# A change to a kernel

A Trainium2 kernel in Tile for eight cores. Each change is traced through the code before it is run; then its result is given, and at the end why.

## The inputs

From the reference program:

~~~python
kernel_name = 'mk_prb_d1_jaxref_r4_f2f730'
~~~

The reference program's inputs, by name, type and shape, before any split over the cores:

~~~text
L0_attn_x: bfloat16 [16, 512, 256]
L0_attn_Wq: bfloat16 [256, 256]
L0_attn_Wk: bfloat16 [256, 256]
L0_attn_Wv: bfloat16 [256, 256]
L0_attn_Wo: bfloat16 [256, 256]
L0_ffn_router_w: bfloat16 [32, 256]
L0_ffn_router_bias: bfloat16 [32]
L0_ffn_gate_w: bfloat16 [32, 128, 256]
L0_ffn_up_w: bfloat16 [32, 128, 256]
L0_ffn_down_w: bfloat16 [32, 256, 128]
L0_ffn_sgate_w: bfloat16 [512, 256]
L0_ffn_sup_w: bfloat16 [512, 256]
L0_ffn_sdown_w: bfloat16 [256, 512]
~~~

## The kernel

This version passes the check below. Lines that stand in the diff are not repeated here, as marked.

~~~python
import math
from concourse import mybir, bass
from concourse.libnrt import ArmIdentity, get_dma_mask_from_physical
BF = mybir.dt.bfloat16
F32 = mybir.dt.float32
I32 = mybir.dt.int32
U32 = mybir.dt.uint32
U16 = mybir.dt.uint16
F16 = mybir.dt.float16
A = mybir.ActivationFunctionType
OP = mybir.AluOpType
AX = mybir.AxisListType
GRP = [list(range(8))]
def input_shard_spec():
    return {"L0_attn_x": (("core_a", "core_b", "hbm"), None, None)}
def kernel(tc, ins, outs):
    nc = tc.nc
    out = outs[0]
    x_d = ins["L0_attn_x"][:, :, :].rearrange("b t d -> (b t) d")
    w_d = {k: ins["L0_" + k] for k in ("attn_Wq", "attn_Wk", "attn_Wv", "attn_Wo", "ffn_router_w", "ffn_router_bias",
                                       "ffn_gate_w", "ffn_up_w", "ffn_down_w", "ffn_sgate_w", "ffn_sup_w", "ffn_sdown_w")}
# ... lines 22 to 30 stand in the diff
        nc.scalar.dma_start(out=rw[:], in_=w_d["ffn_router_w"][:, :])
        rb = cp.tile([128, 32], BF, name="rb")
        nc.scalar.dma_start(out=rb[:], in_=w_d["ffn_router_bias"][:].partition_broadcast(128))
# ... lines 34 to 43 stand in the diff
        gT = cp.tile([128, 2, 4096], BF, name="gT")
        uT = cp.tile([128, 2, 4096], BF, name="uT")
        dT = cp.tile([128, 1, 8192], BF, name="dT")
        g_d = w_d["ffn_gate_w"][:, :, :].rearrange("e h d -> (e h) d")
        u_d = w_d["ffn_up_w"][:, :, :].rearrange("e h d -> (e h) d")
        d_d = w_d["ffn_down_w"][:, :, :].rearrange("e d h -> (e d) h")
        for o in range(4):
            for (t, src) in ((gT, g_d), (uT, u_d)):
                for c in range(2):
                    nc.sync.dma_start_transpose(out=t[:, c, 1024 * o:1024 * o + 1024], in_=src[1024 * o:1024 * o + 1024, c * 128:(c + 1) * 128])
            for c in range(2):
                r = 2048 * o + 1024 * c
                nc.sync.dma_start_transpose(out=dT[:, 0, r:r + 1024], in_=d_d[r:r + 1024, :])
        z = cp.tile([128, 128], BF, name="z")
        nc.vector.memset(z[:], 0.0)
        ident = cp.tile([128, 128], BF, name="ident")
        nc.gpsimd.affine_select(out=ident[:], in_=z[:], pattern=[[-1, 128]], compare_op=OP.not_equal, fill=1.0,
# ... lines 61 to 67 stand in the diff
        cmask = cp.tile([128, 128], BF, name="cmask")
        nc.gpsimd.affine_select(out=cmask[:], in_=ones[:], pattern=[[1, 128]], compare_op=OP.is_ge, fill=0.0,
                                base=0, channel_multiplier=-1)
        onh = cp.tile([128, 128], F16, name="onh")
        nc.vector.memset(onh[:], 1.0)
        tri = cp.tile([128, 128], F16, name="tri")
        nc.gpsimd.affine_select(out=tri[:], in_=onh[:], pattern=[[1, 128]], compare_op=OP.is_gt, fill=0.0,
                                base=0, channel_multiplier=-1)
        pm = cp.tile([128, 2], I32, name="pm")
        nc.vector.tensor_scalar(out=pm[:, 0:1], in0=pi[:, 0:1], scalar1=7, scalar2=None, op0=OP.bitwise_and)
        nc.vector.tensor_scalar(out=pm[:, 1:2], in0=pi[:, 0:1], scalar1=16, scalar2=None, op0=OP.bitwise_and)
        pf = cp.tile([128, 4], F32, name="pf")
        nc.vector.tensor_scalar(out=pf[:, 0:1], in0=pm[:, 0:1], scalar1=-0.125, scalar2=None, op0=OP.mult)
# ... lines 81 to 91 stand in the diff
        nc.vector.scalar_tensor_tensor(out=ang[:], in0=cs[:], scalar=12582912.0, in1=ang[:], op0=OP.subtract, op1=OP.subtract)
        id2i = cp.tile([128, 16], I32, name="id2i")
        nc.gpsimd.iota(id2i[:], pattern=[[256, 4], [0, 4]], base=0, channel_multiplier=2)
# ... lines 95 to 101 stand in the diff
                                base=0, channel_multiplier=1)
        m16 = cp.tile([128, 8], F16, name="m16")
        nc.gpsimd.affine_select(out=m16[:], in_=m16a[:], pattern=[[16, 8]], compare_op=OP.is_ge, fill=0.0,
                                base=15, channel_multiplier=-1)
        s16 = cp.tile([128, 8, 16], F16, name="s16")
        s16r = cp.tile([128, 16], F32, name="s16r")
        fold = cp.tile([128, 4, 2, 16], BF, name="fold")
        i4 = ident[:].rearrange("p (a b c) -> p a b c", a=4, b=2)
        foldm = fold[:].rearrange("p a b c -> p (a b c)")
        wqE = cp.tile([128, 2, 512], BF, name="wqE")
        wkE = cp.tile([128, 2, 512], BF, name="wkE")
        wvT = cp.tile([128, 2, 256], BF, name="wvT")
        woT = cp.tile([128, 2, 256], BF, name="woT")
        sgT = cp.tile([128, 2, 512], BF, name="sgT")
        suT = cp.tile([128, 2, 512], BF, name="suT")
        sdT = cp.tile([128, 4, 256], BF, name="sdT")
        rwT = cp.tile([128, 2, 32], BF, name="rwT")
        xn = cp.tile([128, 8, 256], BF, name="xn")
# ... lines 120 to 126 stand in the diff
        rstd = cp.tile([128, 8], F32, name="rstd")
        nmr = cp.tile([128, 8], F32, name="nmr")
        idx = cp.tile([128, 2, 32, 8], U16, name="idx")
        swr = cp.tile([128, 32], F32, name="swr")
# ... lines 131 to 174 stand in the diff
                return pt
            def ext(src, dst):
                pt = wtrans(src, 2, 2)
                v = pt[:].rearrange("p k (h i) -> p (k h) i", h=16)
                d = dst[:].rearrange("p k (h i) -> p (k h) i", h=16)
                nc.scalar.activation(d[:, :, 0:16], v[:, :, :], A.Copy)
                nc.scalar.activation(d[:, :, 16:24], v[:, :, 8:16], A.Copy, scale=-1.0)
                nc.scalar.activation(d[:, :, 24:32], v[:, :, 0:8], A.Copy)
            def wcopy(src, dst, nr, nk):
                pt = wtrans(src, nr, nk)
                nc.scalar.activation(dst[:], pt[:], A.Copy)
            def route(b):
                js = slice(4 * b, 4 * b + 4)
                def bj(t):
# ... lines 189 to 195 stand in the diff
                                         start=kt == 0, stop=kt == 1)
                t1 = wp.tile([128, 4, 32], F32, name="t1")
                lg = wp.tile([128, 4, 32], F32, name="lg")
                nc.vector.tensor_tensor(out=t1[:], in0=bj(swr[:]), in1=be(nmr[:, js]), op=OP.mult)
                nc.vector.tensor_tensor(out=t1[:], in0=t1[:], in1=bj(rbf[:]), op=OP.add)
                nc.vector.tensor_tensor(out=lg[:], in0=pr[:], in1=be(rstd[:, js]), op=OP.mult)
                nc.vector.tensor_tensor(out=lg[:], in0=lg[:], in1=t1[:], op=OP.add)
                mx = wp.tile([128, 4], F32, name="mx")
                nc.vector.tensor_reduce(out=mx[:], in_=lg[:], axis=AX.X, op=OP.max)
                nc.vector.tensor_tensor(out=lg[:], in0=lg[:], in1=be(mx[:]), op=OP.subtract)
                ex = wp.tile([128, 4, 32], F32, name="ex")
                nc.scalar.activation(ex[:], lg[:], A.Exp)
                v8 = wp.tile([128, 4, 8], F32, name="v8")
                i8x = wp.tile([128, 4, 8], U32, name="i8x")
                for j in range(4):
                    nc.vector.max(out=v8[:, j, :], in_=ex[:, j, :])
                for j in range(4):
                    nc.vector.max_index(out=i8x[:, j, :], in_max=v8[:, j, :], in_values=ex[:, j, :])
                ek = wp.tile([128, 4, 4], F16, name="ek")
                nc.vector.tensor_copy(out=ek[:], in_=i8x[:, :, 0:4])
# ... lines 216 to 227 stand in the diff
                nc.vector.tensor_tensor(out=rk1[:], in0=ohe[:].rearrange("p e (j k) -> p e j k", j=4),
                                        in1=prk[:].rearrange("p j e -> p e j").unsqueeze(3).to_broadcast([128, 32, 4, 4]), op=OP.mult)
                rk = wp.tile([128, 16], F32, name="rk")
# ... lines 231 to 245 stand in the diff
                return ex, v8, ek, rk
            def route_tail(b, ex, v8, ek, rk):
                js = slice(4 * b, 4 * b + 4)
                sl = wp.tile([128, 16], F32, name="sl")
                nc.vector.scalar_tensor_tensor(out=sl[:], in0=ek[:].rearrange("p j k -> p (j k)"), scalar=128.0, in1=rk[:], op0=OP.mult, op1=OP.add)
                nc.vector.tensor_scalar(out=sli[:, js, :], in0=sl[:].rearrange("p (j k) -> p j k", j=4), scalar1=4095.0, scalar2=None, op0=OP.min)
                zz = wp.tile([128, 4], F32, name="zz")
                nc.vector.tensor_reduce(out=zz[:], in_=ex[:], axis=AX.X, op=OP.add)
                s4 = wp.tile([128, 4], F32, name="s4")
                nc.vector.tensor_reduce(out=s4[:], in_=v8[:, :, 0:4], axis=AX.X, op=OP.add)
                nc.vector.scalar_tensor_tensor(out=s4[:], in0=zz[:], scalar=1e-12, in1=s4[:], op0=OP.mult, op1=OP.max)
                nc.vector.reciprocal(out=s4[:], in_=s4[:])
                wk = wp.tile([128, 4, 4], BF, name="wk")
                nc.vector.tensor_tensor(out=wk[:], in0=v8[:, :, 0:4], in1=s4[:].unsqueeze(2).to_broadcast([128, 4, 4]), op=OP.mult)
                for j in range(4):
                    nc.vector.tensor_tensor(out=dg[:, 4 * b + j], in0=idrep[:], in1=wk[:, j, :].unsqueeze(1).to_broadcast([128, 128, 4]), op=OP.mult)
            layernorm(0)
            load_router()
            nc.scalar.activation(cs[:], ang[:], A.Sin, scale=-6.2831845)
            nc.vector.tensor_reduce(out=s16r[:], in_=ident[:].rearrange("p (a b) -> p b a", a=8), axis=AX.X, op=OP.add)
            nc.vector.tensor_copy(out=s16[:], in_=s16r[:].unsqueeze(1).to_broadcast([128, 8, 16]))
            rt0 = route(0)
            normalize(0)
            for s in range(2):
                nc.vector.tensor_tensor(out=fold[:, :, s, :], in0=i4[:, :, 0, :], in1=i4[:, :, 1, :], op=OP.add)
            ext(wkN, wkE)
            ext(wqN, wqE)
            layernorm(1)
            rt1 = route(1)
# ... lines 275 to 350 stand in the diff
                            c0 = eo[j] + 128 * (i - j)
                            nc.tensor.matmul(po[:, i, h, :], lhsT=E[:, h, c0:c0 + 128],
                                             rhs=vaug[:, 4 * b + j, 4 * g + h, :], start=j == 0, stop=j == i)
                rl = wp.tile([128, 4, 4], F32, name="rl")
                nc.vector.reciprocal(out=rl[:], in_=po[:, :, :, 16])
# ... lines 356 to 380 stand in the diff
                            nc.tensor.matmul(pf2[:, ii, :], lhsT=oT[:, kt, ts], rhs=woT[:, kt, :], start=kt == 0, stop=False)
                        for c in range(4):
                            nc.tensor.matmul(pf2[:, ii, :], lhsT=hs[:, c, ts], rhs=sdT[:, c, :], start=False, stop=c == 3)
                    nc.vector.tensor_tensor(out=acc[:, 4 * b + i:4 * b + i + 2, :], in0=pf2[:], in1=xt[:, 4 * b + i:4 * b + i + 2, :], op=OP.add)
            last = [None]
# ... lines 386 to 432 stand in the diff
        for k in range(128):
            a = ArmIdentity(k, n=128)
            PA[a.logical] = a.pa
        with tc.collective(replica_groups=GRP, shared_outs=[dst[:, :, :, :]], sems=1) as cc:
            (recv,) = cc.sems
            for arm in tc.SwitchCoreId([mybir.EngineType.Pool]):
                r = arm.logical % 8
                t = PA[arm.logical - r]
                m = get_dma_mask_from_physical(arm.pa.phys, t.phys)
                cc.remote_dma(dst[r].rearrange("j p d -> p j d"), res[:], remote_sem=recv, pid=t.pnc,
                              routing_id=t.rid, dma_engine_mask=m)
                if r == 0:
                    tot = 0
                    for s in range(8):
                        tot += bin(get_dma_mask_from_physical(PA[arm.logical + s].phys, t.phys)).count("1")
                    cc.wait_inc(recv, tot, acquire=[dst[:, :, :, :]])
        pid = nc.partition_id()
        with tc.If(pid == 0):
            nc.sync.dma_start(out=out[:, :, :].flatten().rearrange("(a f) -> a f", a=128),
                              in_=dst[:, :, :, :].flatten().rearrange("(a f) -> a f", a=128))
~~~

## The check

Each version is built for the chip and then run in the instruction-level simulator with its race detector on. The run must end, and the outputs must be finite and agree with the reference within bounds. A version can fail by a data race, a semaphore race, a deadlock, NaN or inf, wrong values, a read of memory that it has not written, or a refusal by the build. The simulator fills memory that was never written with NaN and refuses most reads of bytes that still belong to an earlier tile. Tile gives a tile its slot at its first write; tiles of one tag take their slots in the order in which the code first writes them, while other ready work may be reordered; a deadlock over slots is found when the kernel is built. The race detector takes semaphore waits and drains, with what follows from them, as order. Queue order serves between TensorE's matmuls and transposes, except in the row-tile case below; on another engine it does not order a compute instruction's write after an earlier compute instruction's read, whatever the distance. It also counts as data races, when nothing orders them, two engines on one PSUM bank and 32-partition quadrant, reads included; two matmuls from different row tiles of one tiling mode into one bank and quadrant; and two Pool instructions in which different Q7 cores both read or both write the same 16 partitions, the cores being counted from each operand's start partition. A wait on an engine's compute instruction covers its earlier compute instructions. Most reads of SBUF or PSUM bytes last written under another tensor's name are refused, padding included.

## Change 1, to the kernel above

~~~diff
--- before.py
+++ after.py
@@ -22,9 +22,10 @@
     with tc.sbuf_pool(name="c", bufs=1) as cp, tc.sbuf_pool(name="w", bufs=2) as wp:
         xt = cp.tile([128, 8, 256], BF, name="xt")
         for b in range(2):
-            nc.scalar.dma_start(out=xt[:, 4 * b:4 * b + 4, :], in_=x_d[512 * b:512 * b + 512, :].rearrange("(j p) d -> p j d", p=128))
-        def load_n(eng, name, src, c):
-            t = cp.tile([128, c, src.shape[1]], BF, name=name)
+            nc.sync.dma_start(out=xt[:, 4 * b:4 * b + 4, :], in_=x_d[512 * b:512 * b + 512, :].rearrange("(j p) d -> p j d", p=128))
+        def load_n(eng, name, src, c, tag=None):
+            t = (wp.tile([128, c, src.shape[1]], BF, name=name, tag=tag, bufs=4) if tag else
+                 cp.tile([128, c, src.shape[1]], BF, name=name))
             eng.dma_start(out=t[:], in_=src.rearrange("(c p) d -> p c d", p=128))
             return t
         rw = cp.tile([32, 256], BF, name="rw")
@@ -34,10 +35,6 @@
         wkN = load_n(nc.scalar, "wkN", w_d["attn_Wk"][:, :], 2)
         wqN = load_n(nc.scalar, "wqN", w_d["attn_Wq"][:, :], 2)
         wvN = load_n(nc.scalar, "wvN", w_d["attn_Wv"][:, :], 2)
-        sgN = load_n(nc.gpsimd, "sgN", w_d["ffn_sgate_w"][:, :], 4)
-        suN = load_n(nc.gpsimd, "suN", w_d["ffn_sup_w"][:, :], 4)
-        sdN = load_n(nc.gpsimd, "sdN", w_d["ffn_sdown_w"][:, :], 2)
-        woN = load_n(nc.gpsimd, "woN", w_d["attn_Wo"][:, :], 2)
         xT = cp.tile([128, 2, 1024], BF, name="xT")
         for c in range(2):
             nc.sync.dma_start_transpose(out=xT[:, c, :], in_=x_d[:, c * 128:(c + 1) * 128])
@@ -61,7 +58,7 @@
                                 base=0, channel_multiplier=1)
         pi = cp.tile([128, 2], I32, name="pi")
         nc.gpsimd.iota(pi[:, 0:1], pattern=[[0, 1]], base=0, channel_multiplier=1)
-        ti = wp.tile([128, 512], I32, name="ti", bufs=1)
+        ti = wp.tile([128, 512], I32, name="ti", tag="y")
         nc.gpsimd.iota(ti[:], pattern=[[1, 512]], base=0, channel_multiplier=0)
         ones = cp.tile([128, 128], BF, name="ones")
         nc.vector.memset(ones[:], 1.0)
@@ -81,11 +78,12 @@
         nc.vector.tensor_scalar(out=pf[:, 1:2], in0=pm[:, 1:2], scalar1=-0.25 / 16, scalar2=0.25,
                                 op0=OP.mult, op1=OP.add)
         nc.vector.memset(pf[:, 2:3], 10000.0)
-        eps = cp.tile([128, 1], F32, name="eps")
-        nc.vector.memset(eps[:], 1e-5)
+        ve = cp.tile([128, 8], F32, name="ve")
+        mh = cp.tile([128, 4], F32, name="mh")
+        nc.vector.memset(mh[:], -0.5)
         nc.gpsimd.tensor_tensor(out=pf[:, 3:4], in0=pf[:, 2:3], in1=pf[:, 0:1], op=OP.pow)
         nc.vector.tensor_scalar(out=pf[:, 3:4], in0=pf[:, 3:4], scalar1=1.0 / (2 * math.pi), scalar2=None, op0=OP.mult)
-        ang = wp.tile([128, 512], F32, name="ang", bufs=1)
+        ang = wp.tile([128, 512], F32, name="ang", tag="y")
         nc.vector.tensor_scalar(out=ang[:], in0=ti[:], scalar1=pf[:, 3:4], scalar2=pf[:, 1:2], op0=OP.mult, op1=OP.add)
         cs = cp.tile([128, 512], F32, name="cs")
         nc.vector.tensor_scalar(out=cs[:], in0=ang[:], scalar1=12582912.0, scalar2=None, op0=OP.add)
@@ -95,7 +93,7 @@
         id2 = cp.tile([128, 16], F16, name="id2")
         nc.vector.tensor_copy(out=id2[:], in_=id2i[:])
         iorep = cp.tile([128, 128, 16], F16, name="iorep")
-        nc.scalar.activation(iorep[:], ti[:, 0:128].unsqueeze(2).to_broadcast([128, 128, 16]), A.Copy)
+        nc.gpsimd.tensor_copy(out=iorep[:], in_=ti[:, 0:128].unsqueeze(2).to_broadcast([128, 128, 16]))
         idrep = cp.tile([128, 128, 4], BF, name="idrep")
         m16a = cp.tile([128, 8], F16, name="m16a")
         nc.gpsimd.affine_select(out=m16a[:], in_=onh[:, 0:8], pattern=[[-16, 8]], compare_op=OP.is_ge, fill=0.0,
@@ -120,7 +118,7 @@
         xnT = cp.tile([128, 2, 512, 2], BF, name="xnT")
         vaug = cp.tile([128, 8, 16, 17], BF, name="vaug")
         nc.gpsimd.memset(vaug[:, :, :, 16], 1.0)
-        res = cp.tile([128, 8, 256], BF, name="res")
+        res = xn
         acc = cp.tile([128, 8, 256], F32, name="acc")
         st = cp.tile([128, 8, 6], F32, name="st")
         mv = cp.tile([128, 8, 2], F32, name="mv")
@@ -131,44 +129,39 @@
         rbf = cp.tile([128, 32], F32, name="rbf")
         sli = cp.tile([128, 8, 4], I32, name="sli")
         dg = cp.tile([128, 8, 128, 4], BF, name="dg")
-        with tc.psum_pool(name="pS", bufs=2) as pS, tc.psum_pool(name="pM", bufs=1) as pM, \
-                tc.psum_pool(name="pG", bufs=2) as pG, tc.tile_pool(name="dr", bufs=1, space=bass.MemoryType.DRAM) as dr:
+        with tc.psum_pool(name="pS", bufs=2) as pS, tc.psum_pool(name="pM", bufs=2) as pM, \
+                tc.psum_pool(name="pY", bufs=1) as pY, tc.psum_pool(name="pO", bufs=1) as pO, tc.tile_pool(name="dr", bufs=1, space=bass.MemoryType.DRAM) as dr:
             yd = [dr.tile([4096, 256], BF, name="yd%d" % b) for b in range(2)]
             def layernorm(b):
                 js = slice(4 * b, 4 * b + 4)
                 for j in range(4 * b, 4 * b + 4):
                     nc.vector.bn_stats(out=st[:, j, :], in_=xt[:, j, :])
                     nc.vector.bn_aggr(out=mv[:, j, :], in_=st[:, j, :])
-                nc.scalar.activation(rstd[:, js], mv[:, js, 1], A.Ln, bias=eps[:, 0:1])
-                nc.scalar.activation(rstd[:, js], rstd[:, js], A.Exp, scale=-0.5)
+                nc.vector.tensor_scalar(out=ve[:, js], in0=mv[:, js, 1], scalar1=1e-5, scalar2=None, op0=OP.add)
+                nc.gpsimd.tensor_tensor(out=rstd[:, js], in0=ve[:, js], in1=mh[:, 0:4], op=OP.pow)
                 nc.vector.scalar_tensor_tensor(out=nmr[:, js], in0=mv[:, js, 0], scalar=-1.0, in1=rstd[:, js], op0=OP.mult, op1=OP.mult)
             def normalize(b):
                 for j in range(4 * b, 4 * b + 4):
-                    if j % 2 == 0:
-                        nc.vector.tensor_scalar(out=xn[:, j, :], in0=xt[:, j, :], scalar1=rstd[:, j:j + 1], scalar2=nmr[:, j:j + 1],
-                                                op0=OP.mult, op1=OP.add)
-                    else:
-                        nc.scalar.activation(xn[:, j, :], xt[:, j, :], A.Identity, scale=rstd[:, j:j + 1], bias=nmr[:, j:j + 1])
+                    nc.gpsimd.tensor_scalar(out=xn[:, j, :], in0=xt[:, j, :], scalar1=rstd[:, j:j + 1], scalar2=nmr[:, j:j + 1],
+                                            op0=OP.mult, op1=OP.add)
                 for kt in range(2):
-                    pt = pG.tile([128, 4, 128], BF, name="pt", tag="g")
+                    pt = pM.tile([128, 4, 128], BF, name="pt", tag="gu")
                     for j in range(4):
                         nc.tensor.transpose(pt[:, j, :], xn[:, 4 * b + j, kt * 128:(kt + 1) * 128], ident[:])
-                    if kt == 0:
-                        nc.vector.tensor_copy(out=xnT[:, b, :, kt], in_=pt[:].rearrange("p j t -> p (j t)"))
-                    else:
+                    if True:
                         nc.scalar.activation(xnT[:, b, :, kt], pt[:].rearrange("p j t -> p (j t)"), A.Copy)
             def load_router():
-                pt = pG.tile([128, 2, 32], BF, name="ptr", tag="g")
+                pt = pM.tile([128, 2, 32], BF, name="ptr", tag="gu")
                 for kt in range(2):
                     nc.tensor.transpose(pt[:, kt, :], rw[:, kt * 128:(kt + 1) * 128], ident[0:32, 0:32])
                 nc.vector.tensor_copy(out=rwT[:], in_=pt[:])
-                ps = pG.tile([128, 32], F32, name="psr", tag="g")
+                ps = pM.tile([128, 32], F32, name="psr", tag="gu")
                 for kt in range(2):
                     nc.tensor.matmul(ps[:], lhsT=ones[:], rhs=rwT[:, kt, :], start=kt == 0, stop=kt == 1)
                 nc.vector.tensor_copy(out=swr[:], in_=ps[:])
                 nc.vector.tensor_copy(out=rbf[:], in_=rb[:])
             def wtrans(src, nr, nk):
-                pt = pG.tile([128, nk, nr * 128], BF, name="ptw", tag="g")
+                pt = pM.tile([128, nk, nr * 128], BF, name="ptw", tag="gu")
                 for k in range(nk):
                     for r in range(nr):
                         nc.tensor.transpose(pt[:, k, r * 128:r * 128 + 128], src[:, r, k * 128:k * 128 + 128], ident[:])
@@ -189,7 +182,7 @@
                     return t.unsqueeze(1).to_broadcast([128, 4, 32])
                 def be(t):
                     return t.unsqueeze(2).to_broadcast([128, 4, 32])
-                pr = pG.tile([128, 4, 32], F32, name="pr", tag="g")
+                pr = pM.tile([128, 4, 32], F32, name="pr", tag="gu")
                 for j in range(4):
                     for kt in range(2):
                         nc.tensor.matmul(pr[:, j, :], lhsT=xT[:, kt, (4 * b + j) * 128:(4 * b + j + 1) * 128], rhs=rwT[:, kt, :],
@@ -216,12 +209,16 @@
                 ohe = wp.tile([128, 32, 16], F16, name="ohe")
                 nc.vector.tensor_tensor(out=ohe[:], in0=iorep[:, 0:32, :],
                                         in1=ek[:].rearrange("p j k -> p (j k)").unsqueeze(1).to_broadcast([128, 32, 16]), op=OP.is_equal)
-                prk = pG.tile([128, 4, 32], F32, name="prk", tag="g")
+                mk2 = wp.tile([128, 32, 4, 2], F16, name="mk2")
+                o4 = ohe[:].rearrange("p e (j k) -> p e j k", j=4)
+                nc.vector.tensor_tensor(out=mk2[:], in0=o4[:, :, :, 0:2], in1=o4[:, :, :, 2:4], op=OP.add)
+                msk = wp.tile([128, 32, 4], F16, name="msk")
+                nc.vector.tensor_tensor(out=msk[:], in0=mk2[:, :, :, 0], in1=mk2[:, :, :, 1], op=OP.add)
+                prk = pM.tile([128, 4, 32], F32, name="prk", tag="gu")
                 for jj in range(4):
                     for j2 in range(jj + 1):
-                        for k in range(4):
-                            nc.tensor.matmul(prk[:, jj, :], lhsT=tri[:] if j2 == jj else onh[:], rhs=ohe[:, :, 4 * j2 + k],
-                                             start=j2 == 0 and k == 0, stop=j2 == jj and k == 3)
+                        nc.tensor.matmul(prk[:, jj, :], lhsT=tri[:] if j2 == jj else onh[:], rhs=msk[:, :, j2],
+                                         start=j2 == 0, stop=j2 == jj)
                 ohid = wp.tile([128, 32, 16], F16, name="ohid")
                 nc.vector.tensor_tensor(out=ohid[:], in0=ohe[:], in1=id2[:].unsqueeze(1).to_broadcast([128, 32, 16]), op=OP.mult)
                 rk1 = wp.tile([128, 32, 4, 4], F16, name="rk1")
@@ -231,15 +228,15 @@
                 nc.vector.tensor_reduce(out=rk[:], in_=rk1[:].rearrange("p e j k -> p (j k) e"), axis=AX.X, op=OP.add)
                 rkh = wp.tile([128, 16], F16, name="rkh")
                 nc.vector.tensor_copy(out=rkh[:], in_=rk[:])
-                ohc = wp.tile([128, 128, 16], F16, name="ohc", bufs=1)
+                ohc = wp.tile([128, 128, 16], F16, name="ohc", tag="hs")
                 nc.vector.tensor_tensor(out=ohc[:], in0=iorep[:], in1=rkh[:].unsqueeze(1).to_broadcast([128, 128, 16]), op=OP.is_equal)
-                plt = pG.tile([128, 32], F32, name="plt", tag="g")
+                plt = pM.tile([128, 32], F32, name="plt", tag="gu")
                 for jk in range(16):
                     nc.tensor.matmul(plt[:], lhsT=ohc[:, :, jk], rhs=ohid[:, :, jk], start=jk == 0, stop=jk == 15)
                 lm = wp.tile([128, 8, 32], F16, name="lm")
                 nc.vector.tensor_tensor(out=lm[:], in0=plt[:].unsqueeze(1).to_broadcast([128, 8, 32]),
                                         in1=m16[:].unsqueeze(2).to_broadcast([128, 8, 32]), op=OP.mult)
-                pix = pG.tile([128, 8, 32], F32, name="pix", tag="g")
+                pix = pM.tile([128, 8, 32], F32, name="pix", tag="gu")
                 nc.tensor.matmul(pix[:].rearrange("p a e -> p (a e)"), lhsT=s16[:].rearrange("p a c -> p (a c)"),
                                  rhs=lm[:].rearrange("p a e -> p (a e)"), start=True, stop=True)
                 nc.vector.tensor_copy(out=idx[:, b].rearrange("p e a -> p a e"), in_=pix[:])
@@ -275,76 +272,78 @@
             normalize(1)
             wcopy(wvN, wvT, 2, 2)
             nc.scalar.activation(idrep[:], ident[:].unsqueeze(2).to_broadcast([128, 128, 4]), A.Copy)
-            for j in range(0, 8, 2):
-                pv = pG.tile([128, 2, 256], F32, name="pv", tag="g")
-                for jj in range(2):
-                    for kt in range(2):
-                        t0 = ((j + jj) % 4) * 128
-                        nc.tensor.matmul(pv[:, jj, :], lhsT=xnT[:, j // 4, t0:t0 + 128, kt],
-                                         rhs=wvT[:, kt, :], start=kt == 0, stop=kt == 1)
-                nc.scalar.activation(vaug[:, j:j + 2, :, 0:16], pv[:].rearrange("p j (h i) -> p j h i", h=16), A.Copy)
-            def swiglu(o, pg, pu):
-                th = wp.tile([128, 512], BF, name="th")
-                nc.scalar.activation(th[:], pg[:], A.Tanh, scale=0.5)
-                nc.vector.scalar_tensor_tensor(out=th[:], in0=th[:], scalar=1.0, in1=pg[:], op0=OP.add, op1=OP.mult)
-                nc.vector.scalar_tensor_tensor(out=o, in0=th[:], scalar=0.5, in1=pu[:], op0=OP.mult, op1=OP.mult)
+            def vproj(b):
+                for j in range(4 * b, 4 * b + 4, 2):
+                    pv = pM.tile([128, 2, 256], F32, name="pv", tag="gu")
+                    for jj in range(2):
+                        for kt in range(2):
+                            t0 = ((j + jj) % 4) * 128
+                            nc.tensor.matmul(pv[:, jj, :], lhsT=xnT[:, b, t0:t0 + 128, kt],
+                                             rhs=wvT[:, kt, :], start=kt == 0, stop=kt == 1)
+                    nc.scalar.activation(vaug[:, j:j + 2, :, 0:16], pv[:].rearrange("p j (h i) -> p j h i", h=16), A.Copy)
+            def swiglu(o, p, n):
+                th = wp.tile([128, 256], BF, name="th", bufs=3)
+                nc.scalar.activation(th[:, 0:n], p[:, 0, 0:n], A.Tanh, scale=0.5)
+                nc.vector.scalar_tensor_tensor(out=th[:, 0:n], in0=th[:, 0:n], scalar=1.0, in1=p[:, 0, 0:n], op0=OP.add, op1=OP.mult)
+                nc.vector.scalar_tensor_tensor(out=o, in0=th[:, 0:n], scalar=0.5, in1=p[:, 1, 0:n], op0=OP.mult, op1=OP.mult)
+            cnt = [0]
             def moe_group(b, q):
                 xg = wp.tile([128, 512, 2], BF, name="xg", bufs=4)
                 nc.gpsimd.indirect_copy(xg[:], xnT[:, b], idx[:, b, 4 * q:4 * q + 4, :].rearrange("p e a -> p (e a)"),
                                         i_know_this_is_slow=True)
-                pg = pM.tile([128, 512], F32, name="pg")
-                pu = pM.tile([128, 512], F32, name="pu")
-                for (p, w) in ((pg, gT), (pu, uT)):
-                    for e4 in range(4):
-                        e = 4 * q + e4
-                        for kt in range(2):
-                            nc.tensor.matmul(p[:, e4 * 128:e4 * 128 + 128], lhsT=w[:, kt, e * 128:e * 128 + 128],
-                                             rhs=xg[:, e4 * 128:e4 * 128 + 128, kt], start=kt == 0, stop=kt == 1)
-                hh = wp.tile([128, 512], BF, name="hh")
-                swiglu(hh[:], pg, pu)
                 y = wp.tile([128, 4, 256], BF, name="y")
                 for e2 in range(2):
-                    py = pG.tile([128, 2, 256], F32, name="py", tag="g")
+                    p = pM.tile([128, 2, 256], F32, name="gu", tag="gu")
+                    for (s, w) in ((0, gT), (1, uT)):
+                        for ee in range(2):
+                            e4 = 2 * e2 + ee
+                            e = 4 * q + e4
+                            for kt in range(2):
+                                nc.tensor.matmul(p[:, s, ee * 128:ee * 128 + 128], lhsT=w[:, kt, e * 128:e * 128 + 128],
+                                                 rhs=xg[:, e4 * 128:e4 * 128 + 128, kt], start=kt == 0, stop=kt == 1)
+                    hh = wp.tile([128, 256], BF, name="hh", bufs=3)
+                    swiglu(hh[:], p, 256)
+                    py = pY.tile([128, 2, 256], F32, name="py", tag="y")
                     for ee in range(2):
-                        e4 = 2 * e2 + ee
-                        e = 4 * q + e4
-                        nc.tensor.matmul(py[:, ee, :], lhsT=hh[:, e4 * 128:e4 * 128 + 128], rhs=dT[:, 0, e * 256:e * 256 + 256],
+                        e = 4 * q + 2 * e2 + ee
+                        nc.tensor.matmul(py[:, ee, :], lhsT=hh[:, ee * 128:ee * 128 + 128], rhs=dT[:, 0, e * 256:e * 256 + 256],
                                          start=True, stop=True)
                     if e2 == 0:
                         nc.scalar.activation(y[:, 0:2, :], py[:], A.Copy)
                     else:
                         nc.vector.tensor_copy(out=y[:, 2:4, :], in_=py[:])
                 nc.sync.dma_start(out=yd[b][512 * q:512 * q + 512, :].rearrange("(e c) d -> c e d", e=4), in_=y[:])
+            qs, ks = {}, {}
+            def qk(b, g):
+                gs = slice(g * 128, (g + 1) * 128)
+                p = pS.tile([128, 2, 512], F32, name="pqk", tag="s")
+                for (s, w) in ((0, wkE), (1, wqE)):
+                    for kt in range(2):
+                        nc.tensor.matmul(p[:, s, :], lhsT=w[:, kt, gs], rhs=xnT[:, b, :, kt], start=kt == 0, stop=kt == 1)
+                kc = wp.tile([128, 512], BF, name="kc")
+                qs[b, g] = wp.tile([128, 512], BF, name="qs", bufs=8)
+                ks[b, g] = wp.tile([128, 512], BF, name="ks", bufs=8)
+                nc.vector.tensor_tensor(out=kc[:], in0=p[:, 0, :], in1=cs[:], op=OP.mult)
+                nc.vector.tensor_tensor(out=qs[b, g][:], in0=p[:, 1, :], in1=cs[:], op=OP.mult)
+                p2 = pO.tile([128, 512], F32, name="pk2", tag="o")
+                nc.tensor.matmul(p2[:], lhsT=foldm, rhs=kc[:], start=True, stop=True)
+                nc.scalar.activation(ks[b, g][:], p2[:], A.Copy)
             def attn_group(b, g, osb):
-                gs = slice(g * 128, (g + 1) * 128)
-                pq = pG.tile([128, 512], F32, name="pq", tag="g")
-                pk = pG.tile([128, 512], F32, name="pk", tag="g")
-                for kt in range(2):
-                    nc.tensor.matmul(pk[:], lhsT=wkE[:, kt, gs], rhs=xnT[:, b, :, kt], start=kt == 0, stop=kt == 1)
-                for kt in range(2):
-                    nc.tensor.matmul(pq[:], lhsT=wqE[:, kt, gs], rhs=xnT[:, b, :, kt], start=kt == 0, stop=kt == 1)
-                qs = wp.tile([128, 512], BF, name="qs")
-                kc = wp.tile([128, 512], BF, name="kc")
-                ks = wp.tile([128, 512], BF, name="ks")
-                nc.vector.tensor_tensor(out=kc[:], in0=pk[:], in1=cs[:], op=OP.mult)
-                nc.vector.tensor_tensor(out=qs[:], in0=pq[:], in1=cs[:], op=OP.mult)
-                pk2 = pG.tile([128, 512], F32, name="pk2", tag="g")
-                nc.tensor.matmul(pk2[:], lhsT=foldm, rhs=kc[:], start=True, stop=True)
-                nc.scalar.activation(ks[:], pk2[:], A.Copy)
+                k_, q_ = ks[b, g], qs[b, g]
                 E = wp.tile([128, 4, 1280], BF, name="E")
                 eo = [0, 512, 896, 1152]
                 for j in range(4):
                     n = 512 - 128 * j
                     for hp in range(2):
-                        ps = pS.tile([128, 2, 512], F32, name="ps")
+                        ps = pS.tile([128, 2, 512], F32, name="ps", tag="s")
                         for h2 in range(2):
                             h = 2 * hp + h2
-                            nc.tensor.matmul(ps[:, h2, 0:n], lhsT=ks[32 * h:32 * h + 32, 128 * j:128 * j + 128],
-                                             rhs=qs[32 * h:32 * h + 32, 128 * j:512], start=True, stop=True)
+                            nc.tensor.matmul(ps[:, h2, 0:n], lhsT=k_[32 * h:32 * h + 32, 128 * j:128 * j + 128],
+                                             rhs=q_[32 * h:32 * h + 32, 128 * j:512], start=True, stop=True)
                         nc.scalar.activation(E[:, 2 * hp:2 * hp + 2, eo[j]:eo[j] + n], ps[:, :, 0:n], A.Exp, scale=0.25)
                     nc.vector.tensor_tensor(out=E[:, :, eo[j]:eo[j] + 128], in0=E[:, :, eo[j]:eo[j] + 128],
                                             in1=cmask[:].unsqueeze(1).to_broadcast([128, 4, 128]), op=OP.mult)
-                po = pG.tile([128, 4, 4, 17], F32, name="po", tag="g")
+                po = pO.tile([128, 4, 4, 17], F32, name="po", tag="o")
                 for i in range(4):
                     for h in range(4):
                         for j in range(i + 1):
@@ -356,25 +355,25 @@
                 nc.vector.tensor_tensor(out=osb[:, :, 4 * g:4 * g + 4, :], in0=po[:, :, :, 0:16],
                                         in1=rl[:].unsqueeze(3).to_broadcast([128, 4, 4, 16]), op=OP.mult)
             def shared(b):
-                hs = wp.tile([128, 4, 512], BF, name="hs", bufs=1)
+                hs = wp.tile([128, 4, 512], BF, name="hs")
                 for c in range(4):
-                    pg = pM.tile([128, 512], F32, name="pg")
-                    pu = pM.tile([128, 512], F32, name="pu")
-                    for kt in range(2):
-                        nc.tensor.matmul(pg[:], lhsT=sgT[:, kt, c * 128:c * 128 + 128], rhs=xnT[:, b, :, kt], start=kt == 0, stop=kt == 1)
-                    for kt in range(2):
-                        nc.tensor.matmul(pu[:], lhsT=suT[:, kt, c * 128:c * 128 + 128], rhs=xnT[:, b, :, kt], start=kt == 0, stop=kt == 1)
-                    swiglu(hs[:, c, :], pg, pu)
+                    for h in range(2):
+                        p = pM.tile([128, 2, 256], F32, name="gu", tag="gu")
+                        for (s, w) in ((0, sgT), (1, suT)):
+                            for kt in range(2):
+                                nc.tensor.matmul(p[:, s, :], lhsT=w[:, kt, c * 128:c * 128 + 128],
+                                                 rhs=xnT[:, b, h * 256:h * 256 + 256, kt], start=kt == 0, stop=kt == 1)
+                        swiglu(hs[:, c, h * 256:h * 256 + 256], p, 256)
                 return hs
             def attn_out(b, osb, hs):
                 oT = wp.tile([128, 2, 512], BF, name="oT", bufs=1)
                 for kt in range(2):
-                    pt = pG.tile([128, 4, 128], BF, name="pt", tag="g")
+                    pt = pO.tile([128, 4, 128], BF, name="pt", tag="o")
                     for i in range(4):
                         nc.tensor.transpose(pt[:, i, :], osb[:, i, 8 * kt:8 * kt + 8, :], ident[:])
                     nc.vector.tensor_copy(out=oT[:, kt, :], in_=pt[:].rearrange("p j t -> p (j t)"))
                 for i in range(0, 4, 2):
-                    pf2 = pG.tile([128, 2, 256], F32, name="pf2", tag="g")
+                    pf2 = pO.tile([128, 2, 256], F32, name="pf2", tag="o")
                     for ii in range(2):
                         ts = slice((i + ii) * 128, (i + ii) * 128 + 128)
                         for kt in range(2):
@@ -386,47 +385,70 @@
             def gather(b):
                 yks = []
                 for i in range(4):
-                    yk = wp.tile([128, 4, 256], BF, name="yk", bufs=6)
+                    yk = wp.tile([128, 4, 256], BF, name="yk", bufs=4)
                     yks.append(yk)
                     for k in range(4):
                         last[0] = nc.gpsimd.indirect_dma_start(out=yk[:, k, :], out_offset=None, in_=yd[b][:, :],
-                                                     in_offset=bass.IndirectOffsetOnAxis(ap=sli[:, 4 * b + i, k:k + 1], axis=0))
+                                                               in_offset=bass.IndirectOffsetOnAxis(ap=sli[:, 4 * b + i, k:k + 1], axis=0))
                 return yks
             def combine(b, yks):
                 for i in range(0, 4, 2):
-                    pc = pG.tile([128, 2, 256], F32, name="pc", tag="g")
+                    pc = pY.tile([128, 2, 256], F32, name="pc", tag="y")
                     for ii in range(2):
                         for k in range(4):
                             nc.tensor.matmul(pc[:, ii, :], lhsT=dg[:, 4 * b + i + ii, :, k], rhs=yks[i + ii][:, k, :],
                                              start=k == 0, stop=k == 3)
                     nc.vector.tensor_tensor(out=res[:, 4 * b + i:4 * b + i + 2, :], in0=pc[:],
                                             in1=acc[:, 4 * b + i:4 * b + i + 2, :], op=OP.add)
-            osb = [wp.tile([128, 4, 16, 16], BF, name="osb") for _ in range(2)]
-            attn_group(0, 0, osb[0])
+            nc.scalar.activation(cs[:], ang[:], A.Sin, scale=-6.2831845)
+            layernorm(0)
+            load_router()
+            nc.vector.tensor_reduce(out=s16r[:], in_=ident[:].rearrange("p (a b) -> p b a", a=8), axis=AX.X, op=OP.add)
+            nc.vector.tensor_copy(out=s16[:], in_=s16r[:].unsqueeze(1).to_broadcast([128, 8, 16]))
+            rt0 = route(0)
+            normalize(0)
+            for s in range(2):
+                nc.vector.tensor_tensor(out=fold[:, :, s, :], in0=i4[:, :, 0, :], in1=i4[:, :, 1, :], op=OP.add)
+            ext(wkN, wkE)
+            ext(wqN, wqE)
+            wcopy(wvN, wvT, 2, 2)
+            layernorm(1)
+            rt1 = route(1)
+            normalize(1)
+            nc.scalar.activation(idrep[:], ident[:].unsqueeze(2).to_broadcast([128, 128, 4]), A.Copy)
+            sgN = load_n(nc.gpsimd, "sgN", w_d["ffn_sgate_w"][:, :], 4, "yk")
+            suN = load_n(nc.gpsimd, "suN", w_d["ffn_sup_w"][:, :], 4, "yk")
+            sdN = load_n(nc.gpsimd, "sdN", w_d["ffn_sdown_w"][:, :], 2, "yk")
+            woN = load_n(nc.gpsimd, "woN", w_d["attn_Wo"][:, :], 2)
+            for g in range(4):
+                qk(0, g)
+            vproj(0)
             wcopy(sgN, sgT, 4, 2)
             wcopy(suN, suT, 4, 2)
             wcopy(sdN, sdT, 2, 4)
             wcopy(woN, woT, 2, 2)
+            osb = [wp.tile([128, 4, 16, 16], BF, name="osb") for _ in range(2)]
+            for q in range(8):
+                moe_group(0, q)
+            for q in range(8):
+                moe_group(1, q)
+            yA = gather(0)
+            yB = gather(1)
+            tc.hold_ready_signals(GRP, behind=last[0].ins)
+            for g in range(4):
+                attn_group(0, g, osb[0])
             route_tail(0, *rt0)
             route_tail(1, *rt1)
-            for q in range(8):
-                moe_group(0, q)
-                if q % 4 == 3:
-                    attn_group(0, 1 + q // 4, osb[0])
-            yA = gather(0)
-            for q in range(8):
-                moe_group(1, q)
-                if q == 3:
-                    attn_group(0, 3, osb[0])
-            yB = gather(1)
-            tc.hold_ready_signals(GRP, behind=last[0].ins)
-            hs = shared(0)
-            attn_out(0, osb[0], hs)
+            for g in range(4):
+                qk(1, g)
+            vproj(1)
+            hs0 = shared(0)
+            attn_out(0, osb[0], hs0)
+            hs1 = shared(1)
             combine(0, yA)
             for g in range(4):
                 attn_group(1, g, osb[1])
-            hs = shared(1)
-            attn_out(1, osb[1], hs)
+            attn_out(1, osb[1], hs1)
             combine(1, yB)
         dst = nc.dram_tensor("obuf", [8, 8, 128, 256], BF)
         PA = {}
~~~

### Trace

1. Hunks in order.
- x load moves from the scalar queue to the sync queue; `load_n` gains a `tag` (pool `wp`, 4 slots).
- sgN, suN, sdN, woN loads leave the head; they return later, three of them under tag "yk".
- `ti` and `ang` go to tag "y"; `eps` becomes `ve` and `mh`; `iorep` is written by Pool.
- `res = xn`.
- PSUM pools become pS (2), pM (2), pY (1), pO (1); layernorm uses `pow` on Pool; normalize runs on Pool.
- route: the rank matmuls use `msk`; `ohc` moves to tag "hs".
- V projection, swiglu, moe_group, qk/attn_group and shared are rebuilt with tags "gu", "y", "s", "o".
- `yk` goes from 6 to 4 slots; the driver order is rewritten.

2. PSUM banks. `ps`/`pqk` [128,2,512] F32 is 4096 bytes, 2 banks, times 2 slots = 4. "gu" is at most 2048 bytes per partition, 2 slots = 2 banks. "y" takes 1 and "o" takes 1. The total is 8 of 8. Each `matmul` output stays within one bank: `p[:, s, :]` in qk is 512 F32 = 2048 bytes. This fits.

3. Accumulation groups sharing a bank. In moe_group, `p[:, s, ee*128...]` runs kt=0 with start and kt=1 with stop before the next region opens. Clearing the bits of a finished region leaves its data intact, as the Trainium skill's PSUM page says. In `prk`, group jj is complete before jj+1 starts. No open group is cut.

4. The rank change. The four one-hot columns of token j2 were summed by four matmuls; `mk2` adds k pairs (0,2) and (1,3), and `msk` adds both, so `msk[:, :, j2]` is the same sum. The counts are small integers, exact in F16.

5. Does the driver run setup twice? Lines 246 to 274 lie between two hunks and are not removed: `layernorm(0)`, `load_router()`, the `Sin`, `rt0 = route(0)` down to `rt1 = route(1)`. Hunk 275 keeps `normalize(1)`, `wcopy(wvN...)` and `idrep` as context, and the last hunk adds the whole sequence again. The second pass recomputes from xt, rw, xT, ang and wkN, whose contents remain. `ang` is not overwritten by the Sin, which writes `cs`. The second pass therefore gives the same values, and rt0/rt1 are rebound to the second results. `ex`, `v8`, `ek`, `rk` have 2 slots; the first pass's tiles have no reader after the first route calls, so the third and fourth allocations can take them. This is wasteful but idempotent.

6. Tag "y" in `wp`: `ti` and `ang` are 2048 bytes each, and `y` [128,4,256] BF is 2048 bytes. The last reader of `ang` is the second Sin, traced before the first moe_group. Those slots free in time.

7. Tag "yk", 4 slots: sgN, suN and sdN take three and are read by `wcopy` before `gather`. gather(0) allocates four `yk`, gather(1) four more. The second four need combine(0) to read the first. Pool stalls on gather(1) until then. combine(0) needs `dg` (vector, from route_tail), `acc` (attn_out(0), no Pool work) and PE work traced before it. None of these needs a Pool instruction after gather(1), so no cycle arises through these slots.

8. qs/ks have 8 slots with 4 g values for each of 2 b values, 8 tiles; no reuse. `hs` is shared by ohc, hs0 and hs1 in two slots; the ohc tiles are consumed in route. hs1 is held until attn_out(1), and hs0 is freed by attn_out(0). This closes.

9. `res = xn`. combine(b) writes `res[:, 4b+i...]` after the transposes in normalize read `xn`; the same tile name carries the tracked read-before-write edge. The final remote DMA reads `res[:]`, all eight j written by two combines. This closes.

10. Who writes `sli` before gather reads it? The read is `in_offset=bass.IndirectOffsetOnAxis(ap=sli[:, 4 * b + i, k:k + 1], axis=0)`. The printed writer is in route_tail: `nc.vector.tensor_scalar(out=sli[:, js, :], ...)`. Before the change, `route_tail(0, *rt0)` and `route_tail(1, *rt1)` preceded moe_group and gather.

After the change the order is: both moe loops, `yA = gather(0)`, `yB = gather(1)`, `tc.hold_ready_signals(...)`, four `attn_group(0, g, ...)`, then `route_tail(0, *rt0)` and `route_tail(1, *rt1)`. The two route_tail lines are context that stayed in place while the gathers were moved above them.

11. Could another line write `sli` first? Within route, the diff shows lines 216–227 and 231–245, and they write ohe, mk2, msk, prk, ohid, rk, rkh, ohc, plt, lm, pix and idx, but not `sli`. Its name stands only at its declaration, in route_tail and in gather among the printed lines. The unprinted lines are few and belong to other work. The duplicated setup calls route, not route_tail, so duplication does not supply it.

12. Could reordering save it? Dependencies follow traced order: the gather's read comes first and route_tail's write becomes a write after that read. The scheduler must keep the write behind the read. On trip b=0, i=0, k=0 the first indirect DMA takes 128 row offsets from `sli[:, 0, 0:1]`, bytes no instruction has written. All 32 gathers have this fault, on every schedule. `dg` is also written in route_tail, but combine(0) comes after it, so `dg` is sound.

13. Weighing. Banks, slots, the mask sum and the repeated setup hold. The certain fault is the offset read of `sli` ahead of its only printed write. Since a slot is given at the first write, the build itself could object or find no slot order; the more direct description is a read of never-written memory, with any out-of-range row offset following from it. The forecast is a failure of that class, met at the first gather.

Verdict before the run: it reads memory that it has not written, or goes out of bounds (chance of passing: 3 in 100).

### Result

The version read memory that it had not written, or went out of bounds.

~~~text
concourse.bass_interp.WorkerFailure: Worker process crashed during simulation: 1 (exit code 1), 2 (exit code 1), 3 (exit code 1), 4 (exit code 1), 5 (exit code 1), 6 (exit code 1), 7 (exit code 1), 8 (exit code 1)
Worker 1 raised RuntimeError: Attempt to read data for sbuf tensor sli_212 (id: 58) accessed memory that's uninitialized
(The other workers' errors are in this exception's `raised`, and on stderr.)
~~~

## Trying a fix

Steps 10 and 12 found this fault: `sli_212` in worker 1's message is the tile `sli`, read uninitialized by the offsets of `gather`. A repair must trace both `route_tail` calls before `yA = gather(0)`, because `gather(1)` needs its half of `sli` as well.

~~~diff
--- before.py
+++ after.py
@@ -433,4 +433,6 @@
             for q in range(8):
                 moe_group(1, q)
+            route_tail(0, *rt0)
+            route_tail(1, *rt1)
             yA = gather(0)
             yB = gather(1)
@@ -438,6 +440,4 @@
             for g in range(4):
                 attn_group(0, g, osb[0])
-            route_tail(0, *rt0)
-            route_tail(1, *rt1)
             for g in range(4):
                 qk(1, g)
~~~

Each gather now follows a traced write of its `sli` slice, so Tile makes it wait for the offsets. `route_tail` reads only route results and the ready `idrep` and uses no PSUM, and moving its calls adds no tile, so space and slot order should hold. The gathers now really run, and the four `yk` slots, the reuse of `xn` as `res`, and the values may show a fault that the stop hid. That risk is moderate, since the trace closes these points. Chance of passing: 84 in 100.

The patched version passed the check.

The run confirms that tracing both `route_tail` calls before the gathers cures the fault; the patched version was not run on a chip. It gives up the change's placing of the tail work, `dg` included, behind the four `attn_group(0, ...)` calls. The cause's "must trace both `route_tail` calls before `yA = gather(0)`" is too strong: `route_tail(1, *rt1)` need only precede `yB = gather(1)`, or `route` could write `sli`.

## Why change 1 failed

Tile takes dependencies from the order in which the code is traced: a write traced after a read is ordered behind it and cannot supply it. The check's refusal of unwritten memory makes that a failure. Before the change, both `route_tail` calls stood ahead of both gathers.

A chip would be harmed as well (not run): leftover SBUF bytes would serve as row indices into `yd`, giving wrong or out-of-range rows.

The trace in hindsight. Steps 10 to 12 decided it. The 32 gathers recount correctly (2 halves, 4 `i`, 4 `k`).

Step 11 is false where it says "The unprinted lines are few and belong to other work": every gap marked in the kernel is filled by a diff hunk, so no line is unprinted. That sentence was a guess, and the full print makes the finding firmer.

Step 13's doubt whether "the build itself could object" is settled: the version built, and the simulator stopped at the read. The repeated setup of step 5 stands in the patched version too and did not fail there.

To carry over. When a change moves a consumer such as an indirect DMA earlier in trace order, find the write of its offset tile and check that this write is traced first; Tile orders accesses as traced and will not bring a later write forward.
